# A change to a kernel

A Trainium2 kernel in raw Bass. Each change is traced through the code before it is run; then its result is given, and at the end why.

## The inputs

From the reference program:

~~~python
kernel_name = 'mk_gnn_preln_d2_gnn_r32_714f70'
~~~

The reference program's inputs, by name, type and shape:

~~~text
x: float32 [3125, 128]
src: int32 [53125]
dst: int32 [53125]
L0_gnn_W_in: float32 [128, 128]
L0_gnn_b_in: float32 [128]
L0_gnn_W1: float32 [128, 256]
L0_gnn_b1: float32 [256]
L0_gnn_W2: float32 [256, 128]
L0_gnn_b2: float32 [128]
L0_gnn_clearance: float32 [1]
L1_gnn_W1: float32 [128, 128]
L1_gnn_b1: float32 [128]
L1_gnn_W2: float32 [128, 128]
L1_gnn_b2: float32 [128]
~~~

## The kernel

This version passes the check below. Parts that the changes do not touch are left out, as marked.

~~~python
from contextlib import ExitStack
import concourse.bass as bass
from concourse import mybir
F32 = mybir.dt.float32
F16 = mybir.dt.float16
I32 = mybir.dt.int32
ALU = mybir.AluOpType
ACT = mybir.ActivationFunctionType
AX = mybir.AxisListType
NODES = 3125
P = 128
FULL = NODES // P
LAST = NODES - FULL * P
TILES = FULL + 1
SHORT = TILES - 1
STACK = 64
EDGES = 53125
FEAT = 128
HID = 256
STEPS = 12
DT = 0.5
EPS = 1e-5
GROUP_TILES = 4
GROUPS = [(0, 4), (4, 4), (8, 4), (12, 4), (16, 4), (21, 4), (20, 1)]
NG = len(GROUPS)
TAIL = NG - 1
SPANS = [(k0 * P, min(nt * P, NODES - k0 * P)) for k0, nt in GROUPS]
K_ORDER = [(k, g) for g, (k0, nt) in enumerate(GROUPS[:TAIL]) for k in range(k0, k0 + nt) if k != SHORT]
K_ORDER += [(SHORT, TAIL - 1), (GROUPS[TAIL][0], TAIL)]
WIN = 5
WINDOWS = NODES // WIN
WQ = 125
WCOLS = WINDOWS // WQ
WROW = TILES * WIN
SLOTS = 128
CHUNK = EDGES // WQ
BANK_WIN = 4
BANKS = 3
BATCH = BANKS * BANK_WIN
BATCHES = WINDOWS // BATCH
RUN = 2
EVERY = 4
TURN_AT = [2 + EVERY * g for g in range(NG)]
PROD_AT = [b + EVERY // 2 for b in TURN_AT]
LO_AT = [b + 4 for b in PROD_AT]
ENTRY_BATCHES = (LO_AT[-1] + 2) // 2 * 2
PACK = 4096
LANES = 32
BLOCK = NODES // 5
HALVES = [(0, 313), (313, BLOCK - 313)]
SUB = 5
TURNS = CHUNK // SUB
OPEN = 1
SCRATCH = TILES * FEAT + 512 + 128 + 1024 + 256 + 512
SPLIT_TOP = 14
LN_SCALE = 2.0**11
ROW_BOUND = 12.0
def gnn_kernel(nc, x, src, dst, W_in, b_in, W1, b1, W2, b2, clearance, G1, gb1, G2, gb2, out):
    ctx = ExitStack()
    with ctx:
        def sb(name, shape, dt):
            return ctx.enter_context(nc.sbuf_tensor(name, shape, dt))
        def sem(name):
            return ctx.enter_context(nc.semaphore(name))
        rdeg_dram = nc.dram_tensor("rdeg_scratch", (NODES,), F32).ap()
        dinv_dram = nc.dram_tensor("dinv_scratch", (NODES,), F32).ap()
        deg_dram = nc.dram_tensor("deg_scratch", (NODES,), F32).ap()
        packed_dram = nc.dram_tensor("packed_scratch", (EDGES,), I32).ap()
        x2_dram = nc.dram_tensor("x2_scratch", (NODES, FEAT), F32).ap()
        rest_dram = nc.dram_tensor("rest_scratch", (TILES, P, NODES), F16).ap()
        adj_flat = sb("adj", [P, TILES * NODES + 1], F16)
        adj = adj_flat[:, 0:TILES * NODES].rearrange("p (k d) -> p k d", k=TILES)
        state = sb("state", [P, TILES, FEAT], F32)
        hi = sb("hi", [P, TILES, FEAT], F16)
        lo = sb("lo", [P, TILES, FEAT], F16)
        w_in = sb("w_in", [FEAT, FEAT], F32)
        w1 = sb("w1", [FEAT, HID], F32)
        w2 = sb("w2", [FEAT, 2, FEAT], F32)
        wg = sb("wg", [FEAT, 2, FEAT], F32)
        bias = sb("bias", [P, 4, FEAT], F32)
# ... lines 81 to 86 left out
        at = [0]
        def col(n):
            at[0] += n
            return cols[:, at[0] - n:at[0]]
# ... lines 91 to 99 left out
        scale = col(STEPS + 1)
# ... lines 101 to 105 left out
        ln_a = col(TILES)
        ln_b = col(TILES)
# ... lines 108 to 121 left out
        hid = [scratch[:, o:o + 1024].rearrange("p (h n) -> p h n", h=2),
               scratch[:, o + 1024:o + 1280].rearrange("p (h n) -> p h n", h=2)]
# ... lines 124 to 171 left out
        def place(n, like=room):
            o[0] += n
            return like[:, o[0] - n:o[0]]
# ... lines 175 to 177 left out
        first = place(1)
# ... lines 179 to 200 left out
        ps = ctx.enter_context(nc.psum_tensor("ps", [128, 8, 512], F32))
        ps_agg = [ps[:, 0, :], ps[:, 1, :], ps[:, 2, :]]
        ps_hid = [ps[:, 3, :], ps[:, 4, :]]
        ps_out = [ps[:, 5, :], ps[:, 6, :]]
        s_x = [sem(f"x_loaded{g}") for g in range(NG)]
        s_w = sem("weights_loaded")
        s_dst = sem("destinations_loaded")
# ... lines 208 to 247 left out
        s_now = sem("step_scales_ready")
        s_hi = sem("hi_ready")
        s_lo = sem("lo_ready")
        s_agg = sem("sums_over_edges_ready")
        s_aggT = sem("means_ready")
        s_hid = sem("hidden_products_ready")
        s_gelu = sem("gelu_ready")
# ... lines 255 to 275 left out
        s_fac = sem("x2_factors_ready")
        s_x2o = [sem(f"x2_stored{g}") for g in range(NG)]
        s_x2i = [sem(f"x2_reloaded{g}") for g in range(NG)]
        s_dinv = [sem(f"dinv_row_loaded{g}") for g in range(NG)]
        s_t = sem("norm_rows_ready")
        s_z = sem("second_layer_rows_ready")
        c_hi = [sem(f"gcn{n}_hi_ready") for n in range(2)]
        c_lo = [sem(f"gcn{n}_split_ready") for n in range(2)]
        c_agg = [sem(f"gcn{n}_sums_ready") for n in range(2)]
# ... lines 285 to 290 left out
        s_diag = sem("loops_added")
# ... lines 292 to 296 left out
        def rows(t, dram, g):
            k0, nt = GROUPS[g]
            k1 = min(k0 + nt, FULL)
            pairs = [(t[:, k0:k1, :], dram[k0 * P:k1 * P, :].rearrange("(k p) f -> p k f", p=P))]
            if k0 + nt == TILES:
                pairs.append((t[0:LAST, SHORT, :], dram[FULL * P:NODES, :]))
            return pairs
        def parts(g):
            return 2 if sum(GROUPS[g]) == TILES else 1
        def tiles_of(t, g):
            k0, nt = GROUPS[g]
            return t[:, k0:k0 + nt, :].rearrange("p k f -> p (k f)")
        def window_layout(a):
            return a.rearrange("(g q d) -> q g d", g=WCOLS, q=WQ)
# ... lines 311 to 426 left out
                def stream_rest(turn, g):
                    c0, n = SPANS[g]
                    with pool.Fori(0, TILES) as k:
                        pool.wait_ge(s_restu, (turn * NG + g) * TILES + k + OPEN)
                        pool.dma_start(rest_tile[:, 0:n],
                                       rest_dram[bass.ds(k, 1), :, c0:c0 + n].rearrange("k p d -> p (k d)")
                                       ).then_inc(s_rest[g], 16)
# ... lines 434 to 437 left out
        def _(pe):
# ... lines 439 to 454 left out
            def degree_total():
                pe.wait_ge(s_deg, 1)
                nc.tensor.matmul(ps[0:1, 6, 64:65], deg_sum[0:WQ, :], ones_col[0:WQ, :], start=True, stop=True
                                 ).then_inc(s_degsum, 1)
            def entry_transpose(g):
                k0, nt = GROUPS[g]
                pe.wait_ge(s_y, g + 1)
                if g == 0:
                    pe.wait_ge(s_flag, 1)
                else:
                    pe.wait_ge(s_yTc, g)
                for i in range(nt):
                    mm = nc.tensor.transpose(ps[:, 6, i * P:(i + 1) * P], state[:, k0 + i, :], ident[:, :])
                mm.then_inc(s_yT, 1)
            def entry_product(g):
                k0, nt = GROUPS[g]
                pe.wait_ge(s_b_in, 32)
                pe.wait_ge(s_yTc, g + 1)
                if g >= 1:
                    pe.wait_ge(s_upd, g)
                nc.tensor.matmul(ps[:, 7, 0:nt * FEAT], ones_row, bias[0:1, 0:1, :].broadcast_to((1, nt, FEAT)),
                                 start=True, stop=False)
                for i in range(nt):
                    mm = nc.tensor.matmul(ps[:, 7, i * FEAT:(i + 1) * FEAT], yT[g % 2][:, i, :], w_in[:, :],
                                          start=False, stop=(i == nt - 1))
                mm.then_inc(s_e, 1)
            def window(buf, w, bank, place):
                b, i_ = w // RUN, w % RUN
                target = bank[:, 0:BANK_WIN * WROW].rearrange("p (k c) -> p k c", k=TILES)
                return nc.tensor.matmul(target[:, :, place * WIN:(place + 1) * WIN], Lb[buf][:, b, :, i_],
                                        Rb[buf][:, b, :, i_].rearrange("p (k d) -> p k d", d=WIN),
                                        start=True, stop=True)
            def multiply(u, i):
                pe.wait_ge(s_lr[u], i + 1)
                pe.wait_ge(s_ev[u], i + OPEN)
                for w in range(BATCH):
                    mm = window(u, w, ps[:, 3 * u + w // BANK_WIN, :], w % BANK_WIN)
                mm.then_inc(s_mm[u], 1)
# ... lines 493 to 503 left out
            pe.wait_ge(s_last[0], 1)
            window(0, 0, ps[:, 6, :], 0).then_inc(s_last[1], 1)
            missed = pe.value_load(flag[0:1, 0:1], min_val=0, max_val=1)
            with pe.If(missed != 0):
                pe.wait_ge(s_last[2], 1)
                pe.wait_ge(g_conv, 1)
                def tile_sum(j, number, left):
                    first = (j * (TILES + 1) + number) * TURNS
                    pe.wait_ge(g_ready, first + 1)
                    for b, (c0, n) in enumerate(HALVES):
                        nc.tensor.matmul(ps[:, b, 0:n], g_zero, c625[:, c0:c0 + n], start=True, stop=False)
                    with pe.Fori(0, TURNS) as c:
                        pe.wait_ge(g_ready, first + c + 1)
                        for s in range(SUB):
                            for b, (c0, n) in enumerate(HALVES):
                                mm = nc.tensor.matmul(ps[:, b, 0:n], left(s), gR[:, s, c0:c0 + n],
                                                      start=False, stop=False)
                        mm.then_inc(g_done, 1)
                    for b, (c0, n) in enumerate(HALVES):
                        mm = nc.tensor.matmul(ps[:, b, 0:n], g_zero, c625[:, c0:c0 + n], start=False, stop=True)
                    mm.then_inc(g_tile, 1)
                with pe.Fori(0, 5) as j:
                    with pe.Fori(0, TILES) as k:
# ... lines 527 to 529 left out
                    pe.wait_ge(g_kept, j * TILES + TILES + OPEN)
                    tile_sum(j, TILES, lambda s: g_one)
                pe.wait_ge(g_degk, 5 + OPEN)
            def edge_sums(turn, g, split, first):
                c0, n = SPANS[g]
                bank = ps_agg[2 if g == TAIL else g % 2][:, 0:n]
                for at, (k, owner) in enumerate(K_ORDER):
                    if g == 0:
                        pe.wait_ge(split, first + owner + 1)
                        if k == SHORT:
                            pe.wait_ge(s_pair, 16)
                    if k == K_ORDER[-1][0]:
                        with pe.If(missed != 0):
                            with pe.Fori(0, TILES) as r:
                                pe.wait_ge(s_rest[g], (turn * TILES + r + 1) * 16)
                                nc.tensor.matmul(bank, hi[:, bass.ds(r, 1), :].rearrange("p k f -> p (k f)"),
                                                 rest_tile[:, 0:n], start=False, stop=False)
                                nc.tensor.matmul(bank, lo[:, bass.ds(r, 1), :].rearrange("p k f -> p (k f)"),
                                                 rest_tile[:, 0:n], start=False, stop=False).then_inc(s_restu, 1)
                    nc.tensor.matmul(bank, hi[:, k, :], adj[:, k, c0:c0 + n], start=(at == 0), stop=False)
                    if k != SHORT:
                        mm = nc.tensor.matmul(bank, lo[:, k, :], adj[:, k, c0:c0 + n], start=False,
                                              stop=(k == K_ORDER[-1][0]))
                return mm
            pe.wait_ge(s_last[2], 1)
            pe.wait_ge(s_w, 16 * 8)
            def step(t):
                def hidden(g):
                    n = SPANS[g][1]
                    pe.wait_ge(s_aggT, t * NG + g + 1 + OPEN)
                    pe.wait_ge(s_gelu, t * 2 * NG + 2 * g + OPEN)
                    for h in range(2):
                        nc.tensor.matmul(ps_hid[h][:, 0:n], w1[:, h * FEAT:(h + 1) * FEAT],
                                         agg[g == TAIL][:, 0:n], start=True, stop=True).then_inc(s_hid, 1)
                def outputs(g):
                    nt = GROUPS[g][1]
                    pe.wait_ge(s_gelu, t * 2 * NG + 2 * g + 2 + OPEN)
                    pe.wait_ge(s_tanh, t * NG + (g if g < TAIL else 0) + OPEN)
                    for i in range(nt):
                        for h in range(2):
                            mm = nc.tensor.matmul(ps_out[g == TAIL][:, i * FEAT:(i + 1) * FEAT],
                                                  hid[g == TAIL][:, h, i * P:(i + 1) * P], w2[:, h, :],
                                                  start=(h == 0), stop=(h == 1))
                    mm.then_inc(s_out, 1)
                for g in range(NG):
                    pe.wait_ge(s_aggT, t * NG + max(g - 1, 0) + OPEN)
                    edge_sums(t, g, s_lo, t * NG).then_inc(s_agg, 1)
                    if g >= 2:
                        outputs(g - 2)
                    if g >= 1:
                        hidden(g - 1)
                hidden(TAIL)
                outputs(TAIL - 1)
                outputs(TAIL)
            with pe.Fori(0, STEPS - 1) as t:
                step(t)
            step(STEPS - 1)
            for layer in range(2):
                def product(g):
                    nt = GROUPS[g][1]
                    pe.wait_ge(c_aggT[layer], g + 1)
                    if 0 < g < TAIL:
                        pe.wait_ge(c_use[layer], g)
                    for i in range(nt):
                        mm = nc.tensor.matmul(ps_out[g == TAIL][:, i * FEAT:(i + 1) * FEAT],
                                              agg[g == TAIL][:, i * P:(i + 1) * P], wg[:, layer, :],
                                              start=True, stop=True)
                    mm.then_inc(c_out[layer], 1)
                for g in range(NG):
                    if 2 <= g < TAIL:
                        pe.wait_ge(c_aggT[layer], g - 1)
                    if layer == 0:
                        pe.wait_ge(s_diag, g + 1)
                    edge_sums(STEPS + layer, g, c_lo[layer], 0).then_inc(c_agg[layer], 1)
                    if g >= 1:
                        product(g - 1)
                    if layer == 0 and g == 3:
                        pe.wait_ge(s_sq, 1)
                        nc.tensor.matmul(ps[:, 7, 0:1], ones_all, top[:, 0:1], start=True, stop=True).then_inc(s_sqT, 1)
                product(TAIL)
        @block.scalar
        def _(act):
            def split_hi(group, state_count, factor):
                act.wait_ge(s_upd, state_count)
                nc.scalar.activation(tiles_of(hi, group), tiles_of(state, group), ACT.Copy, scale=factor
                                     ).then_inc(s_hi, 1)
            for done in (*s_ev, s_gelu, s_tanh):
                act.sem_inc(done, OPEN)
            with nc.allow_non_contiguous_dma("one float on every partition"):
                act.dma_start(decay, clearance.rearrange("(a f) -> a f", a=1).broadcast_to((128, 1))).then_inc(s_decay, 16)
            act.dma_start(w_in[:, :], W_in).then_inc(s_b_in, 16)
            act.dma_start(bias[0:1, 0, :], b_in.rearrange("(a f) -> a f", a=1)).then_inc(s_b_in, 16)
            act.wait_ge(s_packed_out, 32)
            act.dma_start(w1[:, :], W1).then_inc(s_w, 16)
            act.dma_start(w2[:, :, :], W2.rearrange("(h p) f -> p h f", p=FEAT)).then_inc(s_w, 16)
            act.dma_start(wg[:, 0, :], G1).then_inc(s_w, 16)
# ... lines 626 to 631 left out
            def slot_edges(g):
                act.wait_ge(s_keysT, g + 1)
                nc.scalar.activation(edge_i[:, g * WQ:(g + 1) * WQ], ps[:, g, 0:WQ], ACT.Relu).then_inc(s_edge, 1)
            def slot_keys(g):
                act.wait_ge(s_bits, g + 1)
                q = slice(g * WQ, (g + 1) * WQ)
                nc.scalar.activation(key_l[:, q], row_i[:, q], ACT.Copy)
                nc.scalar.activation(key_r[:, q], lane_i[:, q], ACT.Copy).then_inc(s_kc, 1)
# ... lines 640 to 646 left out
            def entry_copy(g):
                nt = GROUPS[g][1]
                act.wait_ge(s_yT, g + 1)
                if g >= 2:
                    act.wait_ge(s_e, g - 1)
                nc.scalar.activation(yT[g % 2][:, 0:nt, :], ps[:, 6, 0:nt * P].rearrange("p (k f) -> p k f", f=P),
                                     ACT.Relu).then_inc(s_yTc, 1)
            def entry_tanh(g):
                act.wait_ge(s_e, g + 1)
                nc.scalar.activation(tiles_of(state, g), ps[:, 7, 0:GROUPS[g][1] * FEAT], ACT.Tanh).then_inc(s_upd, 1)
            def evict(u, i):
                act.wait_ge(s_mm[u], i + 1 + OPEN)
                nc.scalar.activation(
                    adj[:, :, bass.ds((i * 2 + u) * BATCH * WIN, BATCH * WIN)].rearrange(
                        "p k (b c) -> p b k c", b=BANKS),
                    ps[:, 3 * u:3 * u + 3, 0:BANK_WIN * WROW].rearrange(
                        "p b (k c) -> p b k c", k=TILES), ACT.Copy).then_inc(s_ev[u], 1)
            for b in range(ENTRY_BATCHES):
                evict(b % 2, b // 2)
# ... lines 666 to 674 left out
            nc.scalar.activation(
                adj[:, :, NODES - WIN:NODES],
                ps[:, 6, 0:BANK_WIN * WROW].rearrange("p (k c) -> p k c", k=TILES)[:, :, 0:WIN],
                ACT.Copy).then_inc(s_last[2], 1)
            act.wait_ge(s_deg1, 1)
            nc.scalar.activation(root[0:WQ, :], root[0:WQ, :], ACT.Sqrt).then_inc(s_sqrt, 1)
            def step(t, last):
                def gelu(g):
                    n = SPANS[g][1]
                    act.wait_ge(s_out, t * NG + (g if g < TAIL else 0) + OPEN)
                    for h in range(2):
                        act.wait_ge(s_hid, t * 2 * NG + 2 * g + h + 1 + OPEN)
                        nc.scalar.activation(hid[g == TAIL][:, h, 0:n], ps_hid[h][:, 0:n], ACT.Gelu,
                                             bias=b1c[:, h:h + 1], scale=now_unscale
                                             ).then_inc(s_gelu, 1)
                def tanh(g):
                    n = GROUPS[g][1] * FEAT
                    act.wait_ge(s_bias, t * NG + g + 1)
                    act.wait_ge(s_upd, (t + 1) * NG + g)
                    nc.scalar.activation(act_out[:, 0:n], ps_out[g == TAIL][:, 0:n], ACT.Tanh
                                         ).then_inc(s_tanh, 1)
                def next_hi(g):
                    split_hi(g, (t + 1) * NG + g + 1, next_scale[:, :])
                def norm_rows(g, batch_):
                    k0, nt = GROUPS[g]
                    act.wait_ge(s_fac, batch_)
                    act.wait_ge(s_x2o[g], 16 * parts(g))
                    for k in range(k0, k0 + nt):
                        last_ = nc.scalar.activation(state[:, k, :], state[:, k, :], ACT.Relu,
                                                     bias=ln_b[:, k:k + 1], scale=ln_a[:, k:k + 1])
                    last_.then_inc(s_t, 1)
                def norm_hi(g):
                    act.wait_ge(s_t, g + 1)
                    nc.scalar.activation(tiles_of(hi, g), tiles_of(state, g), ACT.Copy).then_inc(c_hi[0], 1)
                act.wait_ge(s_now, t + 1)
                for g in range(1, NG):
                    if last and g == TAIL:
                        norm_rows(3, 2)
                        act.wait_ge(s_agg, (t + 1) * NG)
                        norm_hi(0)
                    if g >= 2:
                        tanh(g - 2)
                    gelu(g - 1)
                    if last and g == 4:
                        for b in range(3):
                            norm_rows(b, 1)
                if last:
                    norm_hi(1)
                    gelu(TAIL)
                    norm_hi(2)
                    tanh(TAIL - 1)
                    norm_hi(3)
                    tanh(TAIL)
                    for g in range(4, NG):
                        norm_rows(g, 3)
                        norm_hi(g)
                else:
                    gelu(TAIL)
                    act.wait_ge(s_agg, (t + 1) * NG)
                    for g in range(3):
                        next_hi(g)
                    tanh(TAIL - 1)
                    for g in range(3, TAIL - 1):
                        next_hi(g)
                    tanh(TAIL)
                    for g in range(TAIL - 1, NG):
                        next_hi(g)
# ... lines 742 to 744 left out
            act.wait_ge(s_top, 1)
            act.wait_ge(c_agg[0], NG)
            for g in range(NG):
                act.wait_ge(s_z, g + 1)
                nc.scalar.activation(tiles_of(hi, g), tiles_of(state, g), ACT.Copy, scale=top[:, 2:3]
                                     ).then_inc(c_hi[1], 1)
        @block.vector
        def _(dve):
            chain = [0]
            def link(ins):
                chain[0] += 1
                ins.then_inc(s_v, 1)
                dve.wait_ge(s_v, chain[0])
            V = nc.vector
# ... lines 759 to 789 left out
            def power_of_two(dst_, inverse, src_):
                link(V.tensor_scalar(dst_.bitcast(I32), src_.bitcast(I32), 0x7F800000, None, ALU.bitwise_and))
                link(V.tensor_scalar(inverse.bitcast(I32), dst_.bitcast(I32), -1.0, float(254 << 23),
                                     ALU.mult, ALU.add))
# ... lines 794 to 798 left out
            def row_statistics(g):
                k0, nt = GROUPS[g]
                for k in range(k0, k0 + nt):
                    last_ = V.bn_stats(stats[:, k, :], state[:, k, :])
                return last_
            def variances():
                for k in range(TILES):
                    last_ = V.bn_aggr(mv[:, k, :], stats[:, k, :])
                link(last_)
                return V.tensor_scalar(ln_b[:, :], mv[:, :, 1], EPS, None, ALU.add)
            def key_group(g):
                dve.wait_ge(s_wedges[g], 16)
                V.tensor_scalar(wedge[:, g, :], wedge_i[:, g, :], wbase[:, g:g + 1], float(LANES * 1023), ALU.subtract,
                                ALU.min).then_inc(s_keys, 1)
            def key_fields(g):
                dve.wait_ge(s_edge, g + 1)
                q = slice(g * WQ, (g + 1) * WQ)
                V.tensor_scalar(row_i[:, q], edge_i[:, q], P - 1, None, ALU.bitwise_and)
                V.tensor_scalar(lane_i[:, q], edge_i[:, q], 7, None, ALU.arith_shift_right).then_inc(s_bits, 1)
            for g in range(NG):
                dve.wait_ge(s_x[g], 16 * parts(g))
                last = row_statistics(g)
                if g >= 2:
# ... lines 822 to 826 left out
            def degree_steps():
                dve.wait_ge(s_kc, WCOLS)
                for d in range(WIN + 1):
                    last_ = V.tensor_scalar(steps16[:, d, :], key_r, float(LANES * d + 1), None, ALU.is_ge)
                last_.then_inc(s_steps, 1)
            def degrees():
                dve.wait_ge(s_counted, 1)
                sums = ps[0:WQ, 6, 0:WCOLS * (WIN + 1)].rearrange("p (g d) -> p g d", d=WIN + 1)
                link(V.tensor_copy(root[0:WQ, :].rearrange("p (g d) -> p g d", d=WIN), sums[:, :, 1:WIN + 1]))
                link(V.tensor_tensor(deg[0:WQ, :].rearrange("p (g d) -> p g d", d=WIN), sums[:, :, 0:WIN],
                                     root[0:WQ, :].rearrange("p (g d) -> p g d", d=WIN), ALU.subtract))
                V.tensor_reduce(deg_sum[0:WQ, :], deg[0:WQ, :], AX.X, ALU.add).then_inc(s_deg, 1)
            def norm_factors():
                dve.wait_ge(s_std, 1)
                link(V.reciprocal(ln_a[:, :], ln_a[:, :]))
                V.scalar_tensor_tensor(out=ln_b[:, :], in0=mv[:, :, 0], scalar=-1.0, in1=ln_a[:, :], op0=ALU.mult,
                                       op1=ALU.mult).then_inc(s_ln, 1)
            def lo_of(group, values, factor):
                k0, nt = GROUPS[group]
                k1 = min(k0 + nt, FULL)
                if k1 < k0 + nt:
                    V.scalar_tensor_tensor(out=hi[STACK:P, SHORT, :], in0=values[0:STACK, SHORT, :],
                                           scalar=factor[0:STACK, :] if factor is not None else 1.0,
                                           in1=hi[0:STACK, SHORT, :], op0=ALU.mult, op1=ALU.subtract)
                return V.scalar_tensor_tensor(out=lo[:, k0:k1, :], in0=values[:, k0:k1, :],
                                              scalar=factor if factor is not None else 1.0,
                                              in1=hi[:, k0:k1, :], op0=ALU.mult, op1=ALU.subtract)
            def split_lo(group, hi_count, factor):
                dve.wait_ge(s_hi, hi_count)
                lo_of(group, state, factor).then_inc(s_lo, 1)
            def bias_of(row_, nt):
                return bias[:, row_:row_ + 1, :].broadcast_to((P, nt, FEAT))
            def one_hots(u, first_window, nw):
                b, w = max(nw // RUN, 1), min(nw, RUN)
                for buf, keys, counts in ((Lb[u], key_l, count_l), (Rb[u], key_r, count_r)):
                    m = buf.shape[2]
                    k_ = keys[:, bass.ds(first_window, nw)].rearrange("p (b o w) -> p b o w", o=1, w=w)
                    c_ = counts[:, :, 0:w].rearrange("p (o i) w -> p o i w", o=1)
                    last_ = V.tensor_tensor(buf[:, 0:b, :, 0:w], c_.broadcast_to((128, b, m, w)),
                                            k_.broadcast_to((128, b, m, w)), ALU.is_equal)
                return last_
            def batch(u, i):
                dve.wait_ge(s_mm[u], i + OPEN)
                one_hots(u, (i * 2 + u) * BATCH, BATCH).then_inc(s_lr[u], 1)
# ... lines 871 to 900 left out
                def turns(j, number, with_left):
                    first_turn = (j * (TILES + 1) + number) * TURNS
                    with dve.Fori(0, TURNS) as c:
                        dve.wait_ge(g_conv, j * per_block + number + 2)
                        dve.wait_ge(g_done, first_turn + c + OPEN)
                        for s in range(SUB):
                            at_ = bass.ds(c * SUB + s, 1)
                            if with_left:
                                V.tensor_scalar(gL[:, s, :], c625[:, 0:128], e_sk[:, at_], None, ALU.is_equal)
                            last_ = V.tensor_scalar(gR[:, s, :], c625, e_dst[:, at_], None, ALU.is_equal)
                        last_.then_inc(g_ready, 1)
                    dve.wait_ge(g_tile, j * (TILES + 1) + number + 1)
# ... lines 913 to 944 left out
            def step(t, last):
                def means(g):
                    c0, n_ = SPANS[g]
                    dve.wait_ge(s_agg, t * NG + g + 1)
                    dve.wait_ge(s_hid, t * 2 * NG + (2 * g if g < TAIL else 0) + OPEN)
                    V.tensor_tensor(agg[g == TAIL][:, 0:n_], ps_agg[2 if g == TAIL else g % 2][:, 0:n_],
                                    row[:, c0:c0 + n_], ALU.mult).then_inc(s_aggT, 1)
                def add_bias(g):
                    nt = GROUPS[g][1]
                    dve.wait_ge(s_out, t * NG + g + 1 + OPEN)
                    p_ = ps_out[g == TAIL][:, 0:nt * FEAT].rearrange("p (k f) -> p k f", f=FEAT)
                    V.tensor_tensor(p_, p_, bias_of(1, nt), ALU.add).then_inc(s_bias, 1)
                def update(g):
                    n_ = GROUPS[g][1] * FEAT
                    dve.wait_ge(s_tanh, t * NG + g + 1 + OPEN)
                    V.scalar_tensor_tensor(out=tiles_of(state, g), in0=tiles_of(state, g), scalar=now_keep,
                                           in1=act_out[:, 0:n_], op0=ALU.mult, op1=ALU.add).then_inc(s_upd, 1)
                def next_lo(g):
                    split_lo(g, (t + 1) * NG + g + 1, next_scale[:, :])
                dve.wait_ge(s_hi, (t + 1) * NG)
                dve.wait_ge(s_lo, (t + 1) * NG)
                V.tensor_scalar(now_unscale, unscale[:, bass.ds(t, 1)], 1.0, None, ALU.mult)
                V.tensor_scalar(next_scale, scale[:, bass.ds(t + 1, 1)], 1.0, None, ALU.mult).then_inc(s_now, 1)
                if last:
                    last_step(means, add_bias, update)
                    return
                for g in range(TAIL):
                    if g >= 2:
                        add_bias(g - 2)
                        update(g - 2)
                    means(g)
                means(TAIL)
                add_bias(TAIL - 2)
                update(TAIL - 2)
                dve.wait_ge(s_now, t + 1)
                for g in range(3):
                    next_lo(g)
                add_bias(TAIL - 1)
                update(TAIL - 1)
                for g in range(3, TAIL - 1):
                    next_lo(g)
                add_bias(TAIL)
                update(TAIL)
                next_lo(TAIL - 1)
                dve.wait_ge(s_hi, (t + 2) * NG)
                V.tensor_copy(now_keep, keep)
                next_lo(TAIL)
            span = NODES + P
            def add_loops(g):
                k0, nt = GROUPS[g]
                k1 = min(k0 + nt, FULL)
                diag = adj_flat[:, k0 * span:k1 * span].rearrange("p (k r) -> p k r", r=span)[:, :, 0:P]
                last_ = V.tensor_tensor(diag, diag, ident[:, :].rearrange("p (o d) -> p o d", o=1).broadcast_to((P, k1 - k0, P)),
                                        ALU.add)
                if k1 < k0 + nt:
                    for p0 in (0, STACK):
                        corner = adj_flat[p0:p0 + LAST, FULL * span:FULL * span + LAST]
                        last_ = V.tensor_tensor(corner, corner, ident[p0:p0 + LAST, p0:p0 + LAST], ALU.add)
                last_.then_inc(s_diag, 1)
            def add_input(g):
                k0, nt = GROUPS[g]
                k1 = min(k0 + nt, FULL)
                dve.wait_ge(s_upd, STEPS * NG + g + 1)
                dve.wait_ge(s_xr[g], 16 * parts(g))
                if k1 < k0 + nt:
                    V.scalar_tensor_tensor(out=state[0:LAST, SHORT, :], in0=state[0:LAST, SHORT, :], scalar=DT,
                                           in1=xload[0:LAST, SHORT, :], op0=ALU.mult, op1=ALU.add)
                V.scalar_tensor_tensor(out=state[:, k0:k1, :], in0=state[:, k0:k1, :], scalar=DT,
                                       in1=xload[:, k0:k1, :], op0=ALU.mult, op1=ALU.add).then_inc(s_x2, 1)
                dve.wait_ge(s_x2, g + 1)
                for i in range(nt):
                    last_ = V.bn_stats(stats2[:, g % 3 * 4 + i, :], state[:, k0 + i, :])
                link(last_)
                for i in range(nt):
                    last_ = V.bn_aggr(mv[:, k0 + i, :], stats2[:, g % 3 * 4 + i, :])
                last_.then_inc(s_x2a, 1)
                dve.wait_ge(s_x2a, g + 1)
            def row_factors(k0, k1):
                k_ = slice(k0, k1)
                a_, b_, t_ = ln_a[:, k_], ln_b[:, k_], guess[:, k_]
                link(V.tensor_scalar(b_, mv[:, k_, 1], EPS, None, ALU.add))
                link(V.tensor_scalar(t_.bitcast(I32), b_.bitcast(I32), 1, None, ALU.arith_shift_right))
                link(V.tensor_scalar(a_.bitcast(I32), t_.bitcast(I32), -1.0, float(0x5F3759DF), ALU.mult, ALU.add))
                for _ in range(3):
                    link(V.tensor_tensor(t_, a_, a_, ALU.mult))
                    link(V.scalar_tensor_tensor(out=t_, in0=t_, scalar=-0.5, in1=b_, op0=ALU.mult, op1=ALU.mult))
                    link(V.scalar_tensor_tensor(out=a_, in0=t_, scalar=1.5, in1=a_, op0=ALU.add, op1=ALU.mult))
                link(V.scalar_tensor_tensor(out=a_, in0=a_, scalar=LN_SCALE, in1=dinv_col[:, k_], op0=ALU.mult,
                                            op1=ALU.mult))
                V.scalar_tensor_tensor(out=b_, in0=mv[:, k_, 0], scalar=-1.0, in1=a_, op0=ALU.mult, op1=ALU.mult
                                       ).then_inc(s_fac, 1)
            def norm_lo(g):
                dve.wait_ge(c_hi[0], g + 1)
                lo_of(g, state, None).then_inc(c_lo[0], 1)
            def last_step(means, add_bias, update):
                for g in range(TAIL):
                    if g >= 2:
                        add_bias(g - 2)
                        update(g - 2)
                    means(g)
                    add_loops(g)
                    if g >= 2:
                        add_input(g - 2)
                    if g == 4:
                        row_factors(0, 12)
                    if g == 5:
                        row_factors(12, 16)
                means(TAIL)
                add_loops(TAIL)
                add_bias(TAIL - 2)
                update(TAIL - 2)
                norm_lo(0)
                add_input(TAIL - 2)
                add_bias(TAIL - 1)
                update(TAIL - 1)
                norm_lo(1)
                norm_lo(2)
                add_input(TAIL - 1)
                add_bias(TAIL)
                update(TAIL)
                add_input(TAIL)
                row_factors(16, TILES)
                for g in range(3, NG):
                    norm_lo(g)
            with dve.Fori(0, STEPS - 1) as t:
                step(t, False)
            step(STEPS - 1, True)
            for layer in range(2):
                def scaled(g):
                    c0, n_ = SPANS[g]
                    dve.wait_ge(c_agg[layer], g + 1)
                    if layer == 0:
                        dve.wait_ge(s_dinv[g], 16)
                    if 0 < g < TAIL:
                        dve.wait_ge(c_out[layer], g)
                    V.tensor_tensor(agg[g == TAIL][:, 0:n_], ps_agg[2 if g == TAIL else g % 2][:, 0:n_],
                                    row[:, c0:c0 + n_], ALU.mult).then_inc(c_aggT[layer], 1)
                def rows_out(g):
                    k0, nt = GROUPS[g]
                    n_ = nt * FEAT
                    dve.wait_ge(c_out[layer], g + 1)
                    p_ = ps_out[g == TAIL][:, 0:n_].rearrange("p (k f) -> p k f", f=FEAT)
                    a_ = act_out[:, 0:n_].rearrange("p (k f) -> p k f", f=FEAT)
# ... lines 1088 to 1090 left out
                    if layer == 0:
# ... lines 1092 to 1094 left out
                        V.scalar_tensor_tensor(out=state[:, k0:k0 + nt, :], in0=a_, scalar=0.0, in1=d_,
                                               op0=ALU.max, op1=ALU.mult).then_inc(s_z, 1)
                        dve.wait_ge(s_z, g + 1)
                    else:
# ... lines 1099 to 1103 left out
                def next_layer_lo(g):
                    dve.wait_ge(c_hi[1], g + 1)
                    lo_of(g, state, top[:, 2:3]).then_inc(c_lo[1], 1)
# ... lines 1107 to 1139 left out
_INS = ["x", "src", "dst", "L0_gnn_W_in", "L0_gnn_b_in", "L0_gnn_W1", "L0_gnn_b1", "L0_gnn_W2", "L0_gnn_b2",
        "L0_gnn_clearance", "L1_gnn_W1", "L1_gnn_b1", "L1_gnn_W2", "L1_gnn_b2"]
_OUTS = [((NODES, FEAT), "float32")]
def kernel(**inputs):
# ... lines 1144 to 1149 left out
    for name in _INS:
        a = _np.ascontiguousarray(inputs[name])
        arrays[f"in_{name}_dram"] = a
        args.append(nc.dram_tensor(f"in_{name}_dram", a.shape, _mybir.dt.from_np(a.dtype), kind="ExternalInput").ap())
    for i, (shape, dtype) in enumerate(_OUTS):
        dt = _mybir.dt.from_np(_np.dtype(dtype))
        args.append(nc.dram_tensor(f"out_{i}_dram", shape, dt, kind="ExternalOutput").ap())
# ... lines 1157 to 1161 left out
~~~

## The check

Each version is built for the chip and then run in the instruction-level simulator with its race detector on. The run must end, and the outputs must be finite and agree with the reference within bounds. A version can fail by a data race, a semaphore race, a deadlock, NaN or inf, wrong values, a read of memory that it has not written, or a refusal by the build. The simulator fills memory that was never written with NaN and refuses most reads of bytes that still belong to an earlier tile.

## Change 1, to the kernel above

~~~diff
--- before.py
+++ after.py
@@ -27,6 +27,8 @@
 SPANS = [(k0 * P, min(nt * P, NODES - k0 * P)) for k0, nt in GROUPS]
 K_ORDER = [(k, g) for g, (k0, nt) in enumerate(GROUPS[:TAIL]) for k in range(k0, k0 + nt) if k != SHORT]
 K_ORDER += [(SHORT, TAIL - 1), (GROUPS[TAIL][0], TAIL)]
+HEAD = 2 * GROUP_TILES
+LAST_HEAD = GROUP_TILES
 WIN = 5
 WINDOWS = NODES // WIN
 WQ = 125
@@ -201,6 +203,7 @@
         ps = ctx.enter_context(nc.psum_tensor("ps", [128, 8, 512], F32))
         ps_agg = [ps[:, 0, :], ps[:, 1, :], ps[:, 2, :]]
         ps_hid = [ps[:, 3, :], ps[:, 4, :]]
+        ps_hid_tail = [ps[:, 7, 0:P], ps[:, 7, P:2 * P]]
         ps_out = [ps[:, 5, :], ps[:, 6, :]]
         s_x = [sem(f"x_loaded{g}") for g in range(NG)]
         s_w = sem("weights_loaded")
@@ -530,12 +533,25 @@
                     pe.wait_ge(g_kept, j * TILES + TILES + OPEN)
                     tile_sum(j, TILES, lambda s: g_one)
                 pe.wait_ge(g_degk, 5 + OPEN)
-            def edge_sums(turn, g, split, first):
+            def edge_sums(turn, g, split, first, part=(0, TILES)):
                 c0, n = SPANS[g]
                 bank = ps_agg[2 if g == TAIL else g % 2][:, 0:n]
-                for at, (k, owner) in enumerate(K_ORDER):
+                his, los = split
+                def product(values, k, is_first, is_last):
+                    return nc.tensor.matmul(bank, values[:, k, :], adj[:, k, c0:c0 + n], start=is_first, stop=is_last)
+                for at in range(*part):
+                    k, owner = K_ORDER[at]
+                    if g == 0 and owner == 0:
+                        if at == 0:
+                            pe.wait_ge(his, first + 1)
+                            for i in range(GROUP_TILES):
+                                product(hi, K_ORDER[i][0], i == 0, False)
+                            pe.wait_ge(los, first + 1)
+                            for i in range(GROUP_TILES):
+                                mm = product(lo, K_ORDER[i][0], False, False)
+                        continue
                     if g == 0:
-                        pe.wait_ge(split, first + owner + 1)
+                        pe.wait_ge(los, first + owner + 1)
                         if k == SHORT:
                             pe.wait_ge(s_pair, 16)
                     if k == K_ORDER[-1][0]:
@@ -546,20 +562,19 @@
                                                  rest_tile[:, 0:n], start=False, stop=False)
                                 nc.tensor.matmul(bank, lo[:, bass.ds(r, 1), :].rearrange("p k f -> p (k f)"),
                                                  rest_tile[:, 0:n], start=False, stop=False).then_inc(s_restu, 1)
-                    nc.tensor.matmul(bank, hi[:, k, :], adj[:, k, c0:c0 + n], start=(at == 0), stop=False)
+                    product(hi, k, at == 0, False)
                     if k != SHORT:
-                        mm = nc.tensor.matmul(bank, lo[:, k, :], adj[:, k, c0:c0 + n], start=False,
-                                              stop=(k == K_ORDER[-1][0]))
+                        mm = product(lo, k, False, k == K_ORDER[-1][0])
                 return mm
             pe.wait_ge(s_last[2], 1)
             pe.wait_ge(s_w, 16 * 8)
-            def step(t):
+            def step(t, last):
                 def hidden(g):
                     n = SPANS[g][1]
                     pe.wait_ge(s_aggT, t * NG + g + 1 + OPEN)
-                    pe.wait_ge(s_gelu, t * 2 * NG + 2 * g + OPEN)
+                    pe.wait_ge(s_gelu, t * 2 * NG + (2 * g if g < TAIL else 0) + OPEN)
                     for h in range(2):
-                        nc.tensor.matmul(ps_hid[h][:, 0:n], w1[:, h * FEAT:(h + 1) * FEAT],
+                        nc.tensor.matmul(ps_hid_tail[h] if g == TAIL else ps_hid[h][:, 0:n], w1[:, h * FEAT:(h + 1) * FEAT],
                                          agg[g == TAIL][:, 0:n], start=True, stop=True).then_inc(s_hid, 1)
                 def outputs(g):
                     nt = GROUPS[g][1]
@@ -572,18 +587,28 @@
                                                   start=(h == 0), stop=(h == 1))
                     mm.then_inc(s_out, 1)
                 for g in range(NG):
-                    pe.wait_ge(s_aggT, t * NG + max(g - 1, 0) + OPEN)
-                    edge_sums(t, g, s_lo, t * NG).then_inc(s_agg, 1)
+                    if g == 0:
+                        edge_sums(t, 0, (s_hi, s_lo), t * NG, (HEAD, TILES)).then_inc(s_agg, 1)
+                    else:
+                        pe.wait_ge(s_aggT, t * NG + g - 1 + OPEN)
+                        edge_sums(t, g, (s_hi, s_lo), t * NG).then_inc(s_agg, 1)
                     if g >= 2:
                         outputs(g - 2)
                     if g >= 1:
                         hidden(g - 1)
                 hidden(TAIL)
+                pe.wait_ge(s_aggT, t * NG + TAIL - 1 + OPEN)
+                if last:
+                    pe.wait_ge(s_diag, 1)
+                    edge_sums(STEPS, 0, (c_hi[0], c_lo[0]), 0, (0, LAST_HEAD))
+                else:
+                    edge_sums(t + 1, 0, (s_hi, s_lo), (t + 1) * NG, (0, HEAD))
                 outputs(TAIL - 1)
                 outputs(TAIL)
+            edge_sums(0, 0, (s_hi, s_lo), 0, (0, HEAD))
             with pe.Fori(0, STEPS - 1) as t:
-                step(t)
-            step(STEPS - 1)
+                step(t, False)
+            step(STEPS - 1, True)
             for layer in range(2):
                 def product(g):
                     nt = GROUPS[g][1]
@@ -600,7 +625,8 @@
                         pe.wait_ge(c_aggT[layer], g - 1)
                     if layer == 0:
                         pe.wait_ge(s_diag, g + 1)
-                    edge_sums(STEPS + layer, g, c_lo[layer], 0).then_inc(c_agg[layer], 1)
+                    edge_sums(STEPS + layer, g, (c_hi[layer], c_lo[layer]), 0,
+                              (LAST_HEAD if layer == 0 and g == 0 else 0, TILES)).then_inc(c_agg[layer], 1)
                     if g >= 1:
                         product(g - 1)
                     if layer == 0 and g == 3:
@@ -684,7 +710,8 @@
                     act.wait_ge(s_out, t * NG + (g if g < TAIL else 0) + OPEN)
                     for h in range(2):
                         act.wait_ge(s_hid, t * 2 * NG + 2 * g + h + 1 + OPEN)
-                        nc.scalar.activation(hid[g == TAIL][:, h, 0:n], ps_hid[h][:, 0:n], ACT.Gelu,
+                        nc.scalar.activation(hid[g == TAIL][:, h, 0:n],
+                                             ps_hid_tail[h] if g == TAIL else ps_hid[h][:, 0:n], ACT.Gelu,
                                              bias=b1c[:, h:h + 1], scale=now_unscale
                                              ).then_inc(s_gelu, 1)
                 def tanh(g):
@@ -695,47 +722,35 @@
                                          ).then_inc(s_tanh, 1)
                 def next_hi(g):
                     split_hi(g, (t + 1) * NG + g + 1, next_scale[:, :])
-                def norm_rows(g, batch_):
-                    k0, nt = GROUPS[g]
-                    act.wait_ge(s_fac, batch_)
-                    act.wait_ge(s_x2o[g], 16 * parts(g))
-                    for k in range(k0, k0 + nt):
-                        last_ = nc.scalar.activation(state[:, k, :], state[:, k, :], ACT.Relu,
-                                                     bias=ln_b[:, k:k + 1], scale=ln_a[:, k:k + 1])
-                    last_.then_inc(s_t, 1)
                 def norm_hi(g):
                     act.wait_ge(s_t, g + 1)
-                    nc.scalar.activation(tiles_of(hi, g), tiles_of(state, g), ACT.Copy).then_inc(c_hi[0], 1)
+                    nc.scalar.activation(tiles_of(hi, g), tiles_of(state, g), ACT.Relu).then_inc(c_hi[0], 1)
                 act.wait_ge(s_now, t + 1)
-                for g in range(1, NG):
-                    if last and g == TAIL:
-                        norm_rows(3, 2)
-                        act.wait_ge(s_agg, (t + 1) * NG)
-                        norm_hi(0)
+                for g in range(1, TAIL):
                     if g >= 2:
                         tanh(g - 2)
                     gelu(g - 1)
-                    if last and g == 4:
-                        for b in range(3):
-                            norm_rows(b, 1)
+                act.wait_ge(s_agg, (t + 1) * NG)
                 if last:
-                    norm_hi(1)
+                    for g in range(3):
+                        norm_hi(g)
+                    tanh(TAIL - 2)
+                    gelu(TAIL - 1)
                     gelu(TAIL)
-                    norm_hi(2)
+                    norm_hi(3)
                     tanh(TAIL - 1)
-                    norm_hi(3)
+                    norm_hi(4)
                     tanh(TAIL)
-                    for g in range(4, NG):
-                        norm_rows(g, 3)
-                        norm_hi(g)
+                    norm_hi(5)
+                    norm_hi(6)
                 else:
+                    for g in range(4):
+                        next_hi(g)
+                    tanh(TAIL - 2)
+                    gelu(TAIL - 1)
                     gelu(TAIL)
-                    act.wait_ge(s_agg, (t + 1) * NG)
-                    for g in range(3):
-                        next_hi(g)
+                    next_hi(4)
                     tanh(TAIL - 1)
-                    for g in range(3, TAIL - 1):
-                        next_hi(g)
                     tanh(TAIL)
                     for g in range(TAIL - 1, NG):
                         next_hi(g)
@@ -844,13 +859,14 @@
             def lo_of(group, values, factor):
                 k0, nt = GROUPS[group]
                 k1 = min(k0 + nt, FULL)
+                op = ALU.max if factor is None else ALU.mult
                 if k1 < k0 + nt:
                     V.scalar_tensor_tensor(out=hi[STACK:P, SHORT, :], in0=values[0:STACK, SHORT, :],
-                                           scalar=factor[0:STACK, :] if factor is not None else 1.0,
-                                           in1=hi[0:STACK, SHORT, :], op0=ALU.mult, op1=ALU.subtract)
+                                           scalar=0.0 if factor is None else factor[0:STACK, :],
+                                           in1=hi[0:STACK, SHORT, :], op0=op, op1=ALU.subtract)
                 return V.scalar_tensor_tensor(out=lo[:, k0:k1, :], in0=values[:, k0:k1, :],
-                                              scalar=factor if factor is not None else 1.0,
-                                              in1=hi[:, k0:k1, :], op0=ALU.mult, op1=ALU.subtract)
+                                              scalar=0.0 if factor is None else factor,
+                                              in1=hi[:, k0:k1, :], op0=op, op1=ALU.subtract)
             def split_lo(group, hi_count, factor):
                 dve.wait_ge(s_hi, hi_count)
                 lo_of(group, state, factor).then_inc(s_lo, 1)
@@ -974,15 +990,15 @@
                         update(g - 2)
                     means(g)
                 means(TAIL)
+                dve.wait_ge(s_now, t + 1)
+                next_lo(0)
                 add_bias(TAIL - 2)
+                next_lo(1)
                 update(TAIL - 2)
-                dve.wait_ge(s_now, t + 1)
-                for g in range(3):
+                for g in range(2, 5):
                     next_lo(g)
                 add_bias(TAIL - 1)
                 update(TAIL - 1)
-                for g in range(3, TAIL - 1):
-                    next_lo(g)
                 add_bias(TAIL)
                 update(TAIL)
                 next_lo(TAIL - 1)
@@ -1033,7 +1049,16 @@
                                             op1=ALU.mult))
                 V.scalar_tensor_tensor(out=b_, in0=mv[:, k_, 0], scalar=-1.0, in1=a_, op0=ALU.mult, op1=ALU.mult
                                        ).then_inc(s_fac, 1)
+            def norm_rows(g):
+                k0, nt = GROUPS[g]
+                dve.wait_ge(s_fac, 1 if g < 3 else 2 if g < 5 else 3)
+                dve.wait_ge(s_x2o[g], 16 * parts(g))
+                for k in range(k0, k0 + nt):
+                    last_ = V.tensor_scalar(state[:, k, :], state[:, k, :], ln_a[:, k:k + 1], ln_b[:, k:k + 1],
+                                            ALU.mult, ALU.add)
+                last_.then_inc(s_t, 1)
             def norm_lo(g):
+                dve.wait_ge(s_t, g + 1)
                 dve.wait_ge(c_hi[0], g + 1)
                 lo_of(g, state, None).then_inc(c_lo[0], 1)
             def last_step(means, add_bias, update):
@@ -1047,25 +1072,32 @@
                         add_input(g - 2)
                     if g == 4:
                         row_factors(0, 12)
-                    if g == 5:
-                        row_factors(12, 16)
+                        for b in range(3):
+                            norm_rows(b)
                 means(TAIL)
-                add_loops(TAIL)
+                norm_lo(0)
                 add_bias(TAIL - 2)
+                norm_lo(1)
                 update(TAIL - 2)
-                norm_lo(0)
                 add_input(TAIL - 2)
+                row_factors(12, 20)
+                norm_rows(3)
                 add_bias(TAIL - 1)
+                norm_lo(2)
+                norm_rows(4)
                 update(TAIL - 1)
-                norm_lo(1)
-                norm_lo(2)
+                norm_lo(3)
                 add_input(TAIL - 1)
+                norm_lo(4)
                 add_bias(TAIL)
                 update(TAIL)
                 add_input(TAIL)
-                row_factors(16, TILES)
-                for g in range(3, NG):
-                    norm_lo(g)
+                row_factors(20, TILES)
+                norm_rows(5)
+                norm_rows(6)
+                add_loops(TAIL)
+                norm_lo(5)
+                norm_lo(6)
             with dve.Fori(0, STEPS - 1) as t:
                 step(t, False)
             step(STEPS - 1, True)
~~~

### Trace

1. Hunks in order.
- Constants `HEAD = 8` and `LAST_HEAD = 4`.
- `ps_hid_tail`: two 128-column slices, both in PSUM bank 7.
- PE `edge_sums`: takes a (hi, lo) semaphore pair and a `part` range. For g == 0, group 0 is done as four hi products, then four lo products.
- PE `hidden`: the tail goes to bank 7, with its `s_gelu` wait relaxed.
- PE `step`: group 0's head for the next turn is issued before `outputs(TAIL - 1)`, into bank 0.
- PE layers: layer 0, g = 0 starts at K_ORDER index 4.
- ACT `gelu`: reads the tail from bank 7.
- ACT: `norm_rows` removed, `norm_hi` becomes Relu, and the order of hi, tanh and gelu changes.
- DVE `lo_of`: `max` with 0.0 when there is no factor.
- DVE `step`: `next_lo` moved earlier.
- DVE: new `norm_rows`, a `s_t` wait in `norm_lo`, and `last_step` reordered.

2. Does the split K_ORDER cover every tile once? K_ORDER is k = 0..15 (owners 0..3), 16..19 (owner 4), 21..23 (owner 5), then (24, 5) and (20, 6), 25 entries. Head 0..7 has owners 0 and 1; the rest is 8..24. At index 0 the owner 0 branch issues k = 0..3 for hi, then lo, and indices 1..3 `continue`. `start` is true only for i == 0, and `stop` only for k = 20. In layer 0, 0..3 and 4..24 also join up. For g > 0 the owner 0 branch is not entered. Coverage is exact.

3. Is bank 0 free when the head starts? Its previous user is group 4 of the same turn, read by `means(4)`, which brings `s_aggT` to t*7 + 5 + OPEN. The added wait is `t * NG + TAIL - 1 + OPEN` = t*7 + 6, the same value with OPEN = 1. `hidden(TAIL)` already waited for t*7 + 8. Between the head and the rest of the sum, PE writes only banks 5 and 6, so the `has_written` bits of bank 0 stay as they are. The first head follows `s_last[2]`, raised by ACT after its evictions. Settled by those waits.

4. Are hi and lo of the next turn ready and safe to overwrite? The head waits for `s_hi` >= (t+1)*7 + 1, then `s_lo` >= (t+1)*7 + 1, then for owner 1 `s_lo` >= (t+1)*7 + 2. `next_lo(1)` itself waited for `s_hi` + 2. ACT writes hi only after `s_agg` >= (t+1)*7, when every read of the old hi and lo is done. DVE's lo writes come after that through `s_hi`. Trips t = 0, 5 and 10 give the same offsets.

5. Does a normal step deadlock? ACT does tanh(0..3) and gelu(0..4), then waits for all `s_agg`. PE's `edge_sums(6)` needs only `means(4)`, and `outputs(3)` needs gelu(3) and tanh(2), so the wait is met. `next_hi(3)` needs update(3), which comes before `means(5)` on DVE. DVE then runs next_lo(0), add_bias(4) (outputs(4), issued before the head), next_lo(1) and update(4) (tanh(4), after next_hi(3)). next_lo(4) needs next_hi(4), after gelu(5) and gelu(6), whose hidden products precede the head. The head needs only next_lo(0) and next_lo(1). outputs(5), tanh(5), update(5), outputs(6) and tanh(6) follow. No cycle.

6. Does the last step deadlock? `norm_rows(0..2)` on DVE come after `row_factors(0, 12)`, and `norm_hi(0..2)` need `s_t` = 3. norm_lo(0) meets norm_hi(0), and the PE head needs `c_lo[0]` = 1 and `s_diag` = 1. After `row_factors(12, 20)`, `norm_rows(3)` lets ACT go on from norm_hi(3) to tanh(5). norm_rows(4) comes before update(5), so norm_hi(4) can follow tanh(5) and norm_lo(4) can follow that. norm_hi(5) needs `s_t` = 6, reached after `row_factors(20, TILES)`. The store that raises `s_x2o` is in left-out lines. On the printed lines there is no cycle.

7. Are the norm values right? `mv` for k = 12..19 is filled by add_input(3) and add_input(4) before `row_factors(12, 20)`; 20..24 after add_input(5) and add_input(6). `s_fac` thresholds 1, 2 and 3 match the groups. State now holds the affine value, hi = fp16(relu(state)), and lo = max(state, 0) - hi. That is the same split as before. The rest of `rows_out` is partly left out; its printed line overwrites state from `a_`.

8. Is `add_loops(TAIL)`, now last, still ordered? It raises `s_diag` to 7 after the group 6 sums were read by `means(TAIL)`. Layer 0 waits for g + 1 before each group. The early head reads columns 0..511 only, and `s_diag` >= 1 covers their diagonal. Closed.

9. Is bank 7 free across turns? The entry products in it were read by `entry_tanh`, before hi and lo existed. The tail's `s_gelu` wait is t*14 + OPEN, so the previous turn's gelu(6) is complete. The layer 0 matmul into `ps[:, 7, 0:1]` follows `outputs(TAIL)`, which waited for `s_gelu` t*14 + 14 + OPEN. Across turns bank 7 is ordered.

10. Is bank 7 ordered within one turn? `hidden(6)` issues h = 0 into columns 0..127 and h = 1 into columns 128..255, each with `.then_inc(s_hid, 1)`. ACT's gelu(6) for h = 0 waits for `t * 2 * NG + 2 * g + h + 1 + OPEN` = t*14 + 13 + OPEN, which the h = 0 matmul alone satisfies. It then reads `ps_hid_tail[0]`. The h = 1 matmul raises the count to 14 and is not covered. Both touch bank 7 on all 128 partitions. Before the change, h = 0 and h = 1 were in banks 3 and 4, and the per-h wait was enough.

11. Does another wait of ACT imply the h = 1 matmul? gelu(6)'s `s_out` wait is t*7 + OPEN, from the previous turn. The preceding tanh(4) waits for `s_bias` t*7 + 5, raised by add_bias(4) after outputs(4), earlier on PE. gelu(5) waits for `s_hid` t*14 + 12, also earlier. Nothing covers the h = 1 write. The Trainium skill's PSUM page says TensorE writing and ScalarE reading one bank and quadrant at once is a collision even at disjoint columns, and asks for guarding by bank × quadrant. By time, gelu(5) has two 512-column activations, so the small second matmul would usually be over before gelu(6). That is timing, not a semaphore.

12. Weighing. Bytes, coverage, head waits and both step orders close. One fault stands: the bank 7 write for h = 1 and the ACT read for h = 0 are unordered in every turn, first at t = 0. It would change no bytes of the read columns, so it appears only if bank conflicts are judged by ordering, or if the two overlap in time. The forecast is a race report on PSUM bank 7; the main doubt is that the likely timing keeps the two apart.

Verdict before the run: it fails with a data race (chance of passing: 42 in 100).

### Result

The version failed with a data race.

~~~text
PsumBankConflict: PSUM bank conflict (core 0): Activation READ(ps) and the earlier PE WRITE(ps) both use PSUM bank 7, partitions 0-31, and nothing orders them: the earlier instruction is PE instruction #1120 and engine Activation is only synchronized with PE instructions through #1119.
Prior Instruction I-1948 :  PE Matmult out=[dt.float32@ps_set+3712:[[4096, 128], [1, 128]]] in=[dt.float32@scratch_set+3712:[[5632, 128], [1, 128]], dt.float32@w1_set+128:[[256, 128], [1, 128]]] start_tensor_calc=True stop_tensor_calc=True tile_size=(128, 128) tile_position=(0, 0)  update:S[hidden_products_ready]++1
Current Instruction I-4131 : ACT Activation wait:S[hidden_products_ready]>=R[Activation_tmp_4128] out=[dt.float32@scratch_set+4864:[[5632, 128], [1, 128]]] in=[dt.float32@ps_set+3584:[[4096, 128], [1, 128]], dt.float32@b1c_set:[[2, 128], [1, 1]], dt.float32@cols_set+59:[[300, 128], [1, 1]], 0] func=ActivationFunctionType.Gelu  update:S[gelu_ready]++1
~~~

## Trying a fix

Step 10 found it: I-4131 is `gelu(TAIL)`, h = 0, reading bank 7 after PE #1119; I-1948, PE #1120, is the h = 1 matmul at float32 offset 3712, bank 7 column 128. The first read must wait for both products.

~~~diff
--- before.py
+++ after.py
@@ -710,5 +710,5 @@
                     act.wait_ge(s_out, t * NG + (g if g < TAIL else 0) + OPEN)
                     for h in range(2):
-                        act.wait_ge(s_hid, t * 2 * NG + 2 * g + h + 1 + OPEN)
+                        act.wait_ge(s_hid, t * 2 * NG + 2 * g + (1 if g == TAIL else h) + 1 + OPEN)
                         nc.scalar.activation(hid[g == TAIL][:, h, 0:n],
                                              ps_hid_tail[h] if g == TAIL else ps_hid[h][:, 0:n], ACT.Gelu,
~~~

For the tail both waits become t*14 + 14 + OPEN, so ACT reads bank 7 only after both matmuls. Neither matmul needs the tail's own gelu, and PE issues both before the next head, so no cycle arises and no count changes. The next tail product already waits for both earlier gelu reads. The main doubt is a second fault in the reordered last step or in left-out lines that the first report stopped short of. Chance of passing: 84 in 100.

The patched version passed the check.

The pass confirms that, in the simulator, making ACT wait for both tail products leaves no reported race and the run ends with values within bounds; the patched version was not run on a chip. The patch cures the fault. It gives up only the overlap of the tail's h = 1 product with its h = 0 gelu. The bank 7 placement and the early head stay. The printed lines show no other place to mend.

## Why change 1 failed

The rule that decides the case is in the message and on the Trainium skill's PSUM page: order two engines' accesses by bank and quadrant, not by address. Before the change the same wait sufficed, since h = 0 and h = 1 lay in banks 3 and 4.

On a chip (not run) the skill page says such an overlap raises `PSUM_COLLISION` and can return wrong data to the reader, even at disjoint columns. Whether the two overlap depends on timing, and nothing in the code prevents it.

The trace in hindsight. The trace's forecast was right. Step 10 decided it: it names the bank, the pair and the wait that covers only h = 0. Step 11 correctly rules out the other ACT waits.

Step 11 is false in "two 512-column activations": group 5 is `(21, 4)`, so its span starts at 2688 and has min(512, 3125 - 2688) = 437 columns. Its `s_hid` count for gelu(5) also drops OPEN: the h = 1 wait is t*14 + 12 + OPEN. Step 10's "raises the count to 14" is short in the same way: the h = 1 matmul raises it to t*14 + 14 + OPEN. Step 8 calls `add_loops(TAIL)` "now last", but `norm_lo(5)` and `norm_lo(6)` follow it in `last_step`. The finding does not rest on any of these.

Step 12's main doubt, whether timing would hide the fault, is settled: the checker judges by ordering. The pass of the patched version, which differs from the failing one only in this wait, shows in the simulator that the orders of steps 5 and 6 end and that the outputs, with the normalisation of step 7, are within bounds. Step 6 leaned on the left-out `s_x2o` store and step 7 on the partly left-out `rows_out`. No second fault showed.

To carry over. When matmul outputs that had a PSUM bank each are packed into one bank, recheck every reader's semaphore count: a wait that covers only the half being read leaves the other half's TensorE write unordered in the same bank and quadrants, unless another wait orders it.
